# A change to a kernel

A Trainium2 kernel in raw Bass. Each change is traced through the code before it is run; then its result is given, and at the end why.

## The inputs

From the reference program:

~~~python
kernel_name = 'mk_decoder_preln_d1_seqx_r4_2f26c4'
~~~

The reference program's inputs, by name, type and shape:

~~~text
x: float32 [1, 2048, 256]
ctx_1024: float32 [1, 1601, 256]
L0_attn_W_qkv: float32 [256, 768]
L0_attn_b_qkv: float32 [768]
L0_attn_ln_w: float32 [256]
L0_attn_ln_b: float32 [256]
L0_xattn_Wq: float32 [256, 256]
L0_xattn_bq: float32 [256]
L0_xattn_Wk: float32 [256, 256]
L0_xattn_bk: float32 [256]
L0_xattn_Wv: float32 [256, 256]
L0_xattn_bv: float32 [256]
L0_xattn_Wo: float32 [256, 256]
L0_xattn_bo: float32 [256]
L0_ffn_Wq: float32 [256, 256]
L0_ffn_bq: float32 [256]
L0_ffn_Wk: float32 [256, 256]
L0_ffn_bk: float32 [256]
L0_ffn_Wv: float32 [256, 256]
L0_ffn_bv: float32 [256]
L0_ffn_Wo: float32 [256, 256]
L0_ffn_bo: float32 [256]
L0_ffn_router_w: float32 [256, 1]
L0_ffn_router_b: float32 [1]
L0_ffn_W1: float32 [4, 256, 1024]
L0_ffn_b1: float32 [4, 1024]
L0_ffn_W2: float32 [4, 1024, 256]
L0_ffn_b2: float32 [4, 256]
L0_ffn_ln1_g: float32 [256]
L0_ffn_ln1_b: float32 [256]
L0_ffn_ln2_g: float32 [256]
L0_ffn_ln2_b: float32 [256]
~~~

## The kernel

This version passes the check below. Parts that the changes do not touch are left out, as marked.

~~~python
import concourse.bass as bass
from concourse import mybir
from contextlib import ExitStack
def decoder_layer_kernel(nc, io, out):
    fp32, fp16, i32 = mybir.dt.float32, mybir.dt.float16, mybir.dt.int32
    ALU = mybir.AluOpType
    ACT = mybir.ActivationFunctionType
    AX = mybir.AxisListType
    P = 128
    T, C = io["x"].shape[1:]
    S_CTX = io["ctx_1024"].shape[1]
    NT = T // P
    KC = C // P
    GRP = 4
    NG = NT // GRP
    QG = GRP * P
# ... lines 17 to 19 left out
    H, D = 16, C // 16
    SLOT = 64
    MROW = 3 * D
# ... lines 23 to 25 left out
    with ctx:
# ... lines 27 to 32 left out
        k_op = sb("k_op", [P, H // 2, T], fp16)
        v_aug = sb("v_aug", [P, NT, H, 2 * D])
        q_arena = sb("q_arena", [P, NT * H * SLOT // 2])
# ... lines 36 to 42 left out
        ROWS = ["xattn_bq", "xattn_bk", "xattn_bv", "xattn_bo", "ffn_bq", "ffn_bk", "ffn_bv", "ffn_bo",
                "ffn_router_w", "ffn_ln1_g", "ffn_ln1_b", "ffn_ln2_g", "ffn_ln2_b"]
        rows = sb("rows", [P, len(ROWS), C])
        def row(name, n=1):
            i = ROWS.index(name)
            return rows[:, i:i + n, :].rearrange("p n c -> p (n c)")
        ident = sb("ident", [P, P])
        ident16 = sb("ident16", [P, P], fp16)
# ... lines 51 to 55 left out
        E, F = io["L0_ffn_W1"].shape[0], io["L0_ffn_W1"].shape[2]
# ... lines 57 to 70 left out
        q_op = q_arena[:, :].bitcast(fp16).rearrange("p (a t) -> p a t", a=H // 2)
        q_tok = sb("q_tok", [P, 2, H, SLOT], fp16)
# ... lines 73 to 81 left out
        xT = carve(p_arena, 512, 2, KC, P)
        s_pair = [ctx.enter_context(nc.psum_tensor(f"s_pair{i}", [P, 1024], fp32)) for i in range(2)]
        singles = [ctx.enter_context(nc.psum_tensor(f"bank{i}", [P, 512], fp32)) for i in range(4, 8)]
        def bank(i):
            return s_pair[i // 2][:, (i % 2) * 512:(i % 2 + 1) * 512] if i < 4 else singles[i - 4][:, :]
# ... lines 87 to 101 left out
        def tile_at(t, stage, n):
            if isinstance(t, int) and not 0 <= t - stage < n:
                return None
            return t - stage
        def some(t, least=1):
            return not isinstance(t, int) or t >= least
# ... lines 108 to 113 left out
        def norm_apply(dve, i, ring, source, dest, steps, count, roots):
# ... lines 115 to 117 left out
            dve.tensor_scalar(dest, source, mean_var[:, ring, 0:1], rstd[:, ring:ring + 1],
                              ALU.subtract, ALU.mult).then_inc(steps, 1)
        def band_tensor(pe):
# ... lines 121 to 123 left out
            def tick(t, r):
                if (i := tile_at(t, 3, NT)) is not None:
                    pe.wait_ge(s["band_st"], i + 1)
                    if some(i):
                        pe.wait_ge(s["band_out"], 5 * i)
                    q, prev = (r - 3) % 4, (r - 4) % 4
                    pe.matmul(bank(7)[:, 0:C], band_st[:, q % 2, 0:P], band_v[:, q, :], start=True, stop=False)
                    pe.matmul(bank(7)[:, 0:C], band_st[:, q % 2, P:2 * P], band_v[:, prev, :],
                              start=False, stop=True).then_inc(s["band_av"], 1)
                if (i := tile_at(t, 2, NT)) is not None:
                    pe.wait_ge(s["band_qkv"], 2 * i + 2)
                    if some(i):
                        pe.wait_ge(s["band_st"], i)
                    q, prev = (r - 2) % 4, (r - 3) % 4
                    for part, keys in ((0, q), (1, prev)):
                        for k in range(KC):
                            last = pe.matmul(bank(6)[:, part * P:(part + 1) * P], band_qk[:, keys, KC + k, :],
                                             band_qk[:, q, k, :], start=k == 0, stop=k == KC - 1)
                    last.then_inc(s["band_s"], 1)
                if (i := tile_at(t, 1, NT)) is not None:
                    pe.wait_ge(s["band_xT"], i + 1)
                    if some(i - 1):
                        pe.wait_ge(s["band_qkv"], 2 * (i - 1))
                    q = (r - 1) % 2
                    for f in range(4):
                        for k in range(KC):
                            pe.matmul(bank(2 + q)[:, f * P:(f + 1) * P], w_band[:, k, f * P:(f + 1) * P], xT[:, q, k, :],
                                      start=k == 0, stop=k == KC - 1)
                    for k in range(KC):
                        last = pe.matmul(bank(4 + q)[:, 0:C], xT[:, q, k, :], w_band[:, k, 2 * C:3 * C],
                                         start=k == 0, stop=k == KC - 1)
                    last.then_inc(s["band_qkv_ps"], 1)
                if (i := tile_at(t, 0, NT)) is not None:
                    pe.wait_ge(s["band_ln"], 4 * i + 4)
                    if some(i - 1):
                        pe.wait_ge(s["band_xT"], i - 1)
                    q = r % 2
                    for k in range(KC):
                        last = pe.transpose(bank(q)[:, k * P:(k + 1) * P], xin[:, q, k * P:(k + 1) * P], ident[:, :])
                    last.then_inc(s["band_xT_ps"], 1)
            ticks(pe, NT, 3, tick)
        def band_scalar(act):
            act.wait_ge(s["const"], 1)
            def tick(t, r):
                if (i := tile_at(t, 3, NT)) is not None:
                    norm_root(act, 2 + (r - 3) % 2, s["band_out"], 5 * i, s["band_root"])
                if (i := tile_at(t, 0, NT)) is not None:
                    norm_root(act, r % 2, s["band_ln"], 4 * i, s["band_ln_root"])
                    act.wait_ge(s["band_xT_ps"], i + 1)
                    if some(i - 1):
                        act.wait_ge(s["band_qkv_ps"], i - 1)
                    act.activation(xT[:, r % 2, :, :], bank(r % 2)[:, 0:C].rearrange("p (k t) -> p k t", k=KC),
                                   ACT.Copy).then_inc(s["band_xT"], 1)
            ticks(act, NT, 3, tick)
        def band_vector(dve):
# ... lines 179 to 181 left out
            def tick(t, r):
                if isinstance(t, int) and t == GRP - 1:
                    dve.wait_ge(s["ld_x"], 16)
                o = bank(7)[:, 0:C]
# ... lines 186 to 194 left out
                if (i := tile_at(t, 2, NT)) is not None:
                    dve.wait_ge(s["band_s"], i + 1)
                    if some(i - 1):
                        dve.wait_ge(s["band_av"], i - 1)
                    dve.tensor_tensor(band_st[:, (r - 2) % 2, :], bank(6)[:, 0:2 * P], band_mask[:, :],
# ... lines 200 to 204 left out
                if (i := tile_at(t, 3, NT)) is not None:
# ... lines 206 to 213 left out
                    dve.scalar_tensor_tensor(x_sb[:, i, :], band_tmp[:, q3, :], rstd[:, ring:ring + 1], x_sb[:, i, :],
                                             ALU.mult, ALU.add).then_inc(s["band_out"], 1)
                if (i := tile_at(t, 0, NT)) is not None:
                    if some(i - 1):
                        dve.wait_ge(s["band_xT_ps"], i - 1)
                    norm_apply(dve, i, r % 2, x_sb[:, i, :], xin[:, r % 2, :], s["band_ln"], 4 * i, s["band_ln_root"])
                if (i := tile_at(t, 1, NT)) is not None:
                    q = (r - 1) % 4
                    dve.wait_ge(s["band_qkv_ps"], i + 1)
                    dve.tensor_tensor(band_qk[:, q, :, :], bank(2 + q % 2).rearrange("p (f t) -> p f t", f=4),
                                      bqk_col[:, :].unsqueeze(2).broadcast_to([P, 4, P]), ALU.add).then_inc(s["band_qkv"], 1)
                    dve.tensor_tensor(band_v[:, q, :], bank(4 + q % 2)[:, 0:C], band_rows[:, 0, :],
                                      ALU.add).then_inc(s["band_qkv"], 1)
            ticks(dve, NT, 3, tick)
        def band_gpsimd(pool):
            pool.wait_ge(s["ld_band"], 16 * 5)
            def tick(t, r):
                if (i := tile_at(t, 1, NT)) is not None:
                    pool.wait_ge(s["band_ln"], 4 * i + 4)
                    pool.tensor_tensor(x_sb[:, i, :], x_sb[:, i, :], band_rows[:, 2, :], ALU.add).then_inc(s["band_xb"], 1)
            ticks(pool, NT, 1, tick)
        def weights_tensor(pe):
# ... lines 236 to 238 left out
            for w in range(4):
                for k in range(KC):
                    for o in range(KC):
                        last = pe.transpose(bank(w)[:, k * C + o * P:k * C + (o + 1) * P],
                                            w_xraw[:, w, o, k * P:(k + 1) * P], ident[:, :])
                last.then_inc(s["xw_ps"], 1)
        def weights_scalar(act):
            for w, dest in enumerate((w_xq[:, :, :], w_xkv[:, :, 0:C], w_xkv[:, :, C:2 * C], w_xo[:, :, :])):
                act.wait_ge(s["xw_ps"], w + 1)
                act.activation(dest, bank(w).rearrange("p (k n) -> p k n", k=KC), ACT.Copy).then_inc(s["xw"], 1)
        HEAD = 6
        qk32 = carve(p_arena, 1024, 2, 2 * C)
        k_tok = carve(p_arena, 2048, 2, H * SLOT // 2)
        k_tok = k_tok.rearrange("p a b -> p (a b)").bitcast(fp16).rearrange("p (a h s) -> p a h s", h=H, s=SLOT)
        at_in = carve(p_arena, 3072, 2, C)
        aT = carve(p_arena, 3584, 2, KC, P)
        class Stage:
            def __init__(self, name, tiles, weights, width, bias, has_q, has_kv, front=None, loaded=None, beside=False):
                self.name, self.tiles, self.weights, self.width = name, tiles, weights, width
# ... lines 258 to 264 stand in the diff
                self.xT_bank, self.proj_banks = (0, (1, 5)) if beside else (2, (3, 4))
            def rows(self, t):
                return CTX_LAST if self.loaded and isinstance(t, int) and t == NCT - 1 else P
# ... lines 268 to 294 stand in the diff
                    if some(i - 1):
# ... lines 296 to 302 stand in the diff
                    last.then_inc(z["proj"], 1)
                if (i := tile_at(t, f + 1, n)) is not None:
                    q, m = (r - f - 1) % 2, st.rows(i)
                    if st.loaded:
                        pe.wait_ge(z[f"in{q}"], 16 * half(i, r - f - 1) + 16)
                    else:
                        pe.wait_ge(z["ln"], 4 * i + 4)
                    if some(i):
                        pe.wait_ge(z["xT"], i)
                    for k in range(KC):
                        last = pe.transpose(bank(st.xT_bank)[:, k * P:k * P + m], st.xin[0:m, q, k * P:(k + 1) * P], ident[0:m, 0:m])
                    last.then_inc(z["xT_ps"], 1)
                if st.front and (i := tile_at(t, 1, n)) is not None:
                    pe.wait_ge(z["aT"], i + 1)
                    if some(i):
                        pe.wait_ge(z["res"], i)
                    for k in range(KC):
                        last = pe.matmul(bank(1)[:, 0:C], aT[:, (r - 1) % 2, k, :], st.front[:, k, :],
                                         start=k == 0, stop=k == KC - 1)
                    last.then_inc(z["o_ps"], 1)
                if st.front and (i := tile_at(t, 0, n)) is not None:
                    pe.wait_ge(z["at"], i + 1)
                    if some(i):
                        pe.wait_ge(z["aT"], i)
# ... lines 327 to 347 stand in the diff
                    if some(i - 1):
                        act.wait_ge(z["proj"], i - 1)
                    act.activation(st.xT[:, q, :, 0:m], bank(st.xT_bank)[:, 0:C].rearrange("p (k t) -> p k t", k=KC)[:, :, 0:m],
                                   ACT.Copy).then_inc(z["xT"], 1)
                if st.front and (i := tile_at(t, 0, n)) is not None:
                    act.wait_ge(z["aT_ps"], i + 1)
                    if some(i - 1):
                        act.wait_ge(z["o_ps"], i - 1)
                    act.activation(aT[:, r % 2, :, :], bank(0)[:, 0:C].rearrange("p (k t) -> p k t", k=KC),
                                   ACT.Copy).then_inc(z["aT"], 1)
                if (i := tile_at(t, f + 2, n)) is not None:
                    q, m = (r - f - 2) % 2, st.rows(i)
                    act.wait_ge(z["hi"], i + 1)
                    if st.has_q:
                        last = act.activation(q_tok[0:m, q, :, D:2 * D], q_tok[0:m, q, :, 0:D], ACT.Copy)
                    if st.has_kv:
                        last = act.activation(k_tok[0:m, q, :, 2 * D:3 * D], k_tok[0:m, q, :, 0:D], ACT.Copy)
# ... lines 365 to 370 stand in the diff
            ck = C if st.has_q else 0
            first = C * (st.has_q + st.has_kv)
            def tick(t, r):
                i, b = tile_at(t, f + 2, n), None if st.loaded else tile_at(t, f, n)
                if i is not None:
                    q, m = (r - f - 2) % 2, st.rows(i)
                    dve.wait_ge(z["proj"], i + 1)
                    dve.tensor_tensor(st.qk[0:m, q, 0:first], bank(st.proj_banks[q])[0:m, 0:first], row(st.bias, first // C)[0:m, :],
                                      ALU.add).then_inc(z["sum"], 1)
                if st.front and b is not None:
                    dve.wait_ge(z["o_ps"], b + 1)
                    dve.wait_ge(z["res_bias"], b + 1)
# ... lines 383 to 393 stand in the diff
                if i is not None:
                    dve.wait_ge(z["sum"], i + 1)
                    parts = []
                    if st.has_q:
                        if some(i - 1):
                            dve.wait_ge(z["qT"], i - 1)
                        parts.append((q_tok[0:m, q, :, :], 2 * D, st.qk[0:m, q, 0:C].rearrange("p (h d) -> p h d", h=H)))
                    if st.has_kv:
                        if some(i - 1):
                            dve.wait_ge(z["kT"], i - 1)
                        parts.append((k_tok[0:m, q, :, :], D, st.qk[0:m, q, ck:ck + C].rearrange("p (h d) -> p h d", h=H)))
                    for op, _, full in parts:
                        last = dve.tensor_copy(op[:, :, 0:D], full)
                    last.then_inc(z["hi"], 1)
                    dve.wait_ge(z["hi"], i + 1)
                    for op, lo, full in parts:
                        last = dve.tensor_tensor(op[:, :, lo:lo + D], full, op[:, :, 0:D], ALU.subtract)
                    last.then_inc(z["split"], 1)
                if not st.loaded and (i := tile_at(t, f, n)) is not None:
                    norm_aggr(dve, (r - f) % 2, z["ln"])
                    if some(i - 1):
                        dve.wait_ge(z["xT_ps"], i - 1)
                        if st.front:
                            dve.wait_ge(z["kept"], i - 1)
                    norm_apply(dve, i, (r - f) % 2, x_sb[:, i, :], st.xin[:, (r - f) % 2, :], z["ln"], 4 * i, z["root"])
            return tick
        def stage_gpsimd(pool, st):
            z, f, n = st.s, st.f, st.tiles
            def tick(t, r):
                if st.front and (i := tile_at(t, 0, n)) is not None:
                    if some(i - 1):
                        pool.wait_ge(z["aT_ps"], i - 1)
                    pool.tensor_tensor(x_sb[:, i, :], x_sb[:, i, :], row("xattn_bo"), ALU.add).then_inc(z["res_bias"], 1)
                    pool.tensor_copy(at_in[:, r % 2, :], attn_tok[:, i, :]).then_inc(z["at"], 1)
                if st.front and (i := tile_at(t, f + 1, n)) is not None:
                    pool.wait_ge(z["ln"], 4 * i + 4)
                    pool.tensor_tensor(src_sb[:, i, :], st.xin[:, (r - f - 1) % 2, :], row("ffn_bo"), ALU.add).then_inc(z["kept"], 1)
            ticks(pool, n, f + 3, tick, HEAD, 2)
        def half(i, r):
            return i // 2 if isinstance(i, int) else (i - r % 2) // 2
        def stage_sync(sp, st):
            z, n = st.s, st.tiles
            def tick(t, r):
                m = st.rows(t)
                if some(t - 1):
                    sp.wait_ge(z["xT_ps"], t - 1)
                sp.dma_start(xin[0:m, r % 2, :], st.loaded[bass.ds(t * P, m), :]).then_inc(z[f"in{r % 2}"], 16)
            ticks(sp, n, 0, tick, HEAD, 2)
        ctx_kv = Stage("ctx", NCT, w_xkv, 2 * C, "xattn_bk", has_q=False, has_kv=True, loaded=io["ctx_1024"][0])
        cross_q = Stage("xq", NT, w_xq, C, "xattn_bq", has_q=True, has_kv=False, beside=True)
        self_qkv = Stage("self", NT, w_fqkv, 3 * C, "ffn_bq", has_q=True, has_kv=True, front=w_xo)
# ... lines 445 to 453 left out
        BLOCKS = 4 * NG
        ITEMS = 32
        LEAD = 12
        RESULT_AT = 3
        nm_part = sb("nm_part", [P, 2, GRP, 4, 2])
        nm = sb("nm", [P, 2, GRP, 32], fp16)
        nm_T = sb("nm_T", [P, 2, GRP, 32], fp16)
        o_sb = sb("o_sb", [P, QG])
        rden = sb("rden", [P, GRP * 4])
        prob = carve(p_arena, 0, 8, QG)
        m_tile, score_bank, o_bank = s_pair, [bank(i) for i in range(4, 7)], bank(7)
        class Attention:
            def __init__(self, name, keys):
                self.tiles = [(i, min(P, keys - i * P)) for i in range(-(-keys // P))]
                self.n = len(self.tiles)
                self.width = -(-keys // 4)
# ... lines 470 to 493 stand in the diff
                b, (a, c, qt), slot = n // ITEMS, at.item(n), at.item_slot[n]
                if part == 0 and slot >= 2:
                    pe.wait_ge(z["m_free"], slot - 1)
                rows, pair, at_q = slice(SLOT * (a % 2), SLOT * (a % 2) + MROW), b % 4 * 2 + a // 2, b // 4 * QG + qt * P
                k0 = at.starts[2 * c + part]
                last = pe.matmul(m_tile[slot % 2][:, part * 512:part * 512 + at.width], q_op[rows, pair, at_q:at_q + P],
                                 k_op[rows, pair, k0:k0 + at.width], start=True, stop=True, tile_position=(SLOT * (a % 2), 0))
                if part == 1:
                    last.then_inc(z["m_ready"], 1)
            def score(b, kt, i):
                m, k, a = at.tiles[kt][1], 4 * (at.n * b + kt) + i, at.heads_at(b, kt)[i]
                if kt == 0 and i == 0:
                    pe.wait_ge(z["q_max"], 16 * 16 * (b + 1))
                if k >= 3:
                    pe.wait_ge(z["exp"], k - 2)
                rows, pair = slice(SLOT * (a % 2), SLOT * (a % 2) + MROW + 1), b % 4 * 2 + a // 2
                pe.matmul(score_bank[k % 3][0:m, :], k_op[rows, pair, kt * P:kt * P + m], q_op[rows, pair, b // 4 * QG:(b // 4 + 1) * QG],
                          start=True, stop=True, tile_position=(SLOT * (a % 2), 0)).then_inc(z["score"], 1)
            def sums(b, kt):
                m, unit = at.tiles[kt][1], at.n * b + kt
                pe.wait_ge(z["exp"], 4 * (unit + 1))
                if kt == 0 and b:
                    pe.wait_ge(z["o_sb"], b)
                for i, a in enumerate(at.heads_at(b, kt)):
                    last = pe.matmul(o_bank[32 * a:32 * a + 32, :], v_aug[0:m, kt, b % 4 * 4 + a, :],
                                     prob[0:m, (4 * unit + i) % 8, :], start=kt == 0, stop=kt == at.n - 1, tile_position=(0, 32 * a))
                last.then_inc(z["pv"], 1)
            def turn_sums(b):
                slot = at.result_slot[b]
                pe.wait_ge(z["m_free"], slot - 1)
                pe.wait_ge(z["o_sb"], b + 1)
# ... lines 525 to 549 stand in the diff
        def attention_scalar(act, at):
            z = at.s
            def read_sums(b):
                act.wait_ge(z["pv"], at.n * (b + 1))
                if b:
                    act.wait_ge(z["m_ready"], at.result_slot[b - 1] + 1)
                act.activation(o_sb[:, :], o_bank, ACT.Copy).then_inc(z["o_sb"], 1)
            for b in range(BLOCKS):
                for kt, m in at.tiles:
                    unit = at.n * b + kt
                    for i in range(4):
                        k = 4 * unit + i
                        act.wait_ge(z["score"], k + 1)
                        if i == 0 and unit >= 2:
                            act.wait_ge(z["pv"], unit - 1)
                        act.activation(prob[0:m, k % 8, :], score_bank[k % 3][0:m, :], ACT.Exp, scale=SCALE).then_inc(z["exp"], 1)
                    if kt == 0 and b:
                        read_sums(b - 1)
            read_sums(BLOCKS - 1)
        def attention_vector(dve, at):
            z = at.s
            def maximum(n):
                b, (a, c, qt), slot = n // ITEMS, at.item(n), at.item_slot[n]
                dve.wait_ge(z["m_ready"], slot + 1)
                dve.tensor_reduce(nm_part[:, b % 2, qt, a, c:c + 1],
                                  m_tile[slot % 2][:, :].rearrange("p (h k) -> p h k", h=2)[:, :, 0:at.width],
                                  AX.XY, ALU.max, negate=True).then_inc(z["m_free"], 1)
                if n % ITEMS == ITEMS - 1:
                    dve.wait_ge(z["m_free"], slot + 1)
                    dve.tensor_reduce(nm[:, b % 2, :, 0:4], nm_part[:, b % 2, :, :, :], AX.X, ALU.min).then_inc(z["nm"], 1)
                    dve.wait_ge(z["nm"], b + 1)
                    if b >= 2:
                        dve.wait_ge(z["q_max"], 16 * 16 * (b - 1))
                    dve.transpose(nm_T[:, b % 2, :, :].rearrange("p q r -> p (q r)"),
                                  nm[:, b % 2, :, :].rearrange("p q r -> p (q r)")).then_inc(z["nm_T"], 1)
            def result(b):
                slot = at.result_slot[b]
                turned = m_tile[slot % 2][:, 0:512].rearrange("p (q a d) -> p q a d", q=GRP, a=4)
                by_q = rden[:, :].rearrange("p (q a) -> p q a", a=4)
                dve.wait_ge(z["m_ready"], slot + 1)
                if b:
                    dve.wait_ge(z["m_free"], at.result_slot[b - 1] + 1)
                dve.reciprocal(by_q, turned[:, :, :, D]).then_inc(z["recip"], 1)
                dve.wait_ge(z["recip"], b + 1)
# ... lines 594 to 606 stand in the diff
            z = at.s
            for b in range(BLOCKS):
                sp.wait_ge(z["nm_T"], b + 1)
                for a in range(4):
                    for qt in range(GRP):
                        row, at_q = SLOT * (a % 2) + MROW, b // 4 * QG + qt * P
                        sp.dma_start(q_op[row:row + 1, b % 4 * 2 + a // 2, at_q:at_q + P].rearrange("p (i r) -> p i r", i=4),
                                     nm_T[a:P:32, b % 2, qt, :]).then_inc(z["q_max"], 16)
        cross = Attention("cross", S_CTX)
        selfa = Attention("selfa", T)
        post = sems(*("post_" + n for n in ("at", "aT_ps", "aT", "o_ps", "ln", "root", "norm", "apply", "product", "key")))
        post_sum = band_tmp
        product = xin
        key = carve(p_arena, 1024, NT)
        def post_gpsimd(pool):
            pool.wait_ge(selfa.s["m_free"], selfa.slots)
            def tick(t, r):
                if (i := tile_at(t, 0, NT)) is not None:
                    if some(i - 1):
                        pool.wait_ge(post["post_aT_ps"], i - 1)
                    pool.tensor_copy(at_in[:, r % 2, :], attn_tok[:, i, :]).then_inc(post["post_at"], 1)
                if (i := tile_at(t, 3, NT)) is not None:
                    pool.wait_ge(post["post_norm"], i + 1)
                    if some(i - 1):
# ... lines 631 to 633 left out
        def post_tensor(pe):
            z = post
            def tick(t, r):
                if (i := tile_at(t, 1, NT)) is not None:
                    pe.wait_ge(z["post_aT"], i + 1)
                    if some(i - 1):
                        pe.wait_ge(z["post_ln"], 3 * (i - 1) - 2)
                    for k in range(KC):
                        last = pe.matmul(bank(1 + (r - 1) % 2)[:, 0:C], aT[:, (r - 1) % 2, k, :], w_fo[:, k, :], start=k == 0, stop=k == KC - 1)
                    last.then_inc(z["post_o_ps"], 1)
                if (i := tile_at(t, 0, NT)) is not None:
                    pe.wait_ge(z["post_at"], i + 1)
                    if some(i):
                        pe.wait_ge(z["post_aT"], i)
                    for k in range(KC):
                        last = pe.transpose(bank(0)[:, k * P:(k + 1) * P], at_in[:, r % 2, k * P:(k + 1) * P], ident[:, :])
                    last.then_inc(z["post_aT_ps"], 1)
            ticks(pe, NT, 2, tick, HEAD, 2)
        def post_scalar(act):
            z = post
            def tick(t, r):
                if (i := tile_at(t, 0, NT)) is not None:
                    act.wait_ge(z["post_aT_ps"], i + 1)
                    if some(i - 1):
                        act.wait_ge(z["post_o_ps"], i - 1)
                    act.activation(aT[:, r % 2, :, :], bank(0)[:, 0:C].rearrange("p (k t) -> p k t", k=KC),
                                   ACT.Copy).then_inc(z["post_aT"], 1)
                if (i := tile_at(t, 4, NT)) is not None:
                    act.wait_ge(z["post_product"], i + 1)
                    act.activation(product[:, (r - 4) % 2, :], product[:, (r - 4) % 2, :], ACT.Copy,
                                   accum_out=key[:, bass.ds(i, 1)]).then_inc(z["post_key"], 1)
# ... lines 665 to 669 left out
        def post_vector(dve):
            z = post
            def tick(t, r):
                i, b = tile_at(t, 1, NT), tile_at(t, 2, NT)
                q, p = (r - 1) % 2, (r - 2) % 2
                if i is not None:
                    if some(i - 1):
                        dve.wait_ge(z["post_norm"], i - 1)
                    dve.wait_ge(z["post_o_ps"], i + 1)
                    dve.tensor_tensor(post_sum[:, q, :], bank(1 + q)[:, 0:C], src_sb[:, i, :], ALU.add).then_inc(z["post_ln"], 1)
# ... lines 680 to 687 left out
                if b is not None:
# ... lines 689 to 691 left out
                    dve.scalar_tensor_tensor(src_sb[:, b, :], post_sum[:, p, :], rstd[:, p:p + 1], row("ffn_ln1_b"),
                                             ALU.mult, ALU.add).then_inc(z["post_norm"], 1)
# ... lines 694 to 698 left out
        moe = sems(*("moe_" + n for n in ("weights", "consts", "const_f", "route", "rank_ps", "count_ps", "token_ps",
                                          "rows_stored", "in0", "in1", "res0", "res1", "xT_ps", "xT", "w1", "w2", "b1", "h_ps", "relu",
                                          "y_ps", "kept", "apply", "stored0", "stored1", "ln", "root", "xb")))
# ... lines 702 to 704 left out
        w1_sb = k_op[:, :, :].rearrange("p a b -> p (a b)").bitcast(fp32)
# ... lines 706 to 716 left out
        before_token, ones = (band_mask[:, i * P // 2:(i + 1) * P // 2].bitcast(fp16) for i in range(2))
# ... lines 718 to 726 left out
        chosen = small(E * NT // 2).bitcast(fp16).rearrange("p (e t) -> p e t", t=NT)
        place = small(E, NT)
        counts, full, first = small(E), small(E, NT), small(E)
        tiles_of, place_f = small(E), small(NT)
        after, slot_f = small(NS, E), small(NS)
        slot_expert = small(NS).bitcast(i32)
        dest, place_in, place_tile = (small(NT).bitcast(i32) for _ in range(3))
        place_in_f, place_tile_f = small(NT), small(NT)
        in_tile, of_token = small(NT, NS), small(NT * NS // 2).bitcast(fp16).rearrange("p (t s) -> p t s", s=NS)
        in_row = carve(p_arena, 2560, NT * P // 2).bitcast(fp16).rearrange("p (t r) -> p t r", r=P)
# ... lines 737 to 741 left out
        place_ps, count_ps, token_ps = bank(5)[:, 0:E * NT], bank(6)[:, 0:E * NT], bank(7)[:, 0:NS]
        def by_tile(rows):
            return rows.rearrange("(t p) c -> p t c", p=P)
# ... lines 745 to 760 left out
        def moe_constants(pool):
# ... lines 762 to 769 left out
            pool.wait_ge(self_qkv.s["ln"], 4 * NT)
            pool.tensor_tensor(x_sb[:, :, :], x_sb[:, :, :], row("ffn_ln2_b").unsqueeze(1).broadcast_to([P, NT, C]),
                               ALU.add).then_inc(moe["moe_xb"], 1)
        def moe_gpsimd(pool):
# ... lines 774 to 776 left out
            for t in range(NS + 4):
                if t < NS:
# ... lines 779 to 781 left out
                    pool.indirect_dma_start(out=xs_in[:, t % 2, :], out_offset=None, in_=x_rows,
                                            in_offset=bass.IndirectOffsetOnAxis(ap=gather_row[:, t:t + 1], axis=0)
                                            ).then_inc(z[f"moe_in{t % 2}"], 16)
                if 0 <= (i := t - 3) < NS:
                    if i >= 2:
                        pool.wait_ge(z["moe_apply"], 3 * (i - 1))
                    pool.indirect_dma_start(out=res_in[:, i % 2, :], out_offset=None, in_=res_rows,
                                            in_offset=bass.IndirectOffsetOnAxis(ap=gather_row[:, i:i + 1], axis=0)
                                            ).then_inc(z[f"moe_res{i % 2}"], 16)
                if 0 <= (i := t - 4) < NS:
                    pool.wait_ge(z["moe_apply"], 3 * i + 3)
                    pool.indirect_dma_start(out=out[0], in_=y_out[:, i % 2, :], in_offset=None,
                                            out_offset=bass.IndirectOffsetOnAxis(ap=scatter_row[:, i:i + 1], axis=0),
                                            bounds_check=T - 1, oob_is_err=False).then_inc(z[f"moe_stored{i % 2}"], 16)
        def moe_tensor(pe):
# ... lines 797 to 810 left out
            def tick(t, r):
                if (i := tile_at(t, 2, NS)) is not None:
# ... lines 813 to 815 left out
                    if some(i - 1):
                        pe.wait_ge(z["moe_relu"], FC * (i - 1))
                    for c in range(FC):
                        for k in range(KC):
                            last = pe.matmul(bank(2 * q + c // 4)[:, (c % 4) * P:(c % 4 + 1) * P], w1_use[:, k, c * P:(c + 1) * P],
                                             xsT[:, q, k, :], start=k == 0, stop=k == KC - 1)
                        last.then_inc(z["moe_h_ps"], 1)
                if (i := tile_at(t, 1, NS)) is not None:
                    q = (r - 1) % 2
                    pe.wait_ge(z[f"moe_in{q}"], 16 * half(i, r - 1) + 16)
                    if some(i - 1):
                        pe.wait_ge(z["moe_xT"], i - 1)
                    for k in range(KC):
                        last = pe.transpose(bank(4 + 3 * q)[:, k * P:(k + 1) * P], xs_in[:, q, k * P:(k + 1) * P], ident[:, :])
# ... lines 830 to 840 left out
        def moe_scalar(act):
# ... lines 842 to 845 left out
            def tick(t, r):
# ... lines 847 to 856 left out
                if (i := tile_at(t, 1, NS)) is not None:
                    act.activation(w1_use.rearrange("p k f -> p (k f)"), w1_sb[:, bass.ds(e * WIDE, WIDE)], ACT.Copy).then_inc(z["moe_w1"], 1)
                    if some(i):
                        act.wait_ge(z["moe_relu"], FC * i)
                    act.activation(b1_use[:, :], b1_col[:, :, :].rearrange("p e c -> p (e c)")[:, bass.ds(e * FC, FC)],
                                   ACT.Copy).then_inc(z["moe_b1"], 1)
# ... lines 863 to 868 left out
        def moe_vector(dve):
# ... lines 870 to 873 left out
            dve.memset(first[:, 0:1], 0.0).then_inc(z["moe_const_f"], 1)
# ... lines 875 to 879 left out
            dve.tensor_scalar(key, key, router_bias[:, :], None, ALU.add).then_inc(z["moe_route"], 1)
# ... lines 881 to 897 left out
            dve.tensor_reduce(counts, count_ps.rearrange(by_expert, t=NT), AX.X, ALU.add).then_inc(z["moe_route"], 1)
# ... lines 899 to 901 left out
            dve.tensor_reduce(tiles_of, full, AX.X, ALU.add).then_inc(z["moe_route"], 1)
            for e in range(1, E):
                dve.wait_ge(z["moe_route"], 11 + e)
                dve.tensor_tensor(first[:, e:e + 1], first[:, e - 1:e], tiles_of[:, e - 1:e], ALU.add).then_inc(z["moe_route"], 1)
            dve.wait_ge(z["moe_route"], 11 + E)
            dve.wait_ge(z["moe_rank_ps"], 1)
            dve.scalar_tensor_tensor(place, spread(first, NT), float(P), place_ps.rearrange(by_expert, t=NT),
                                     ALU.mult, ALU.add).then_inc(z["moe_route"], 1)
# ... lines 910 to 912 left out
            dve.tensor_reduce(place_f, place.rearrange("p e t -> p t e"), AX.X, ALU.add).then_inc(z["moe_route"], 1)
            dve.wait_ge(z["moe_route"], 14 + E)
            dve.tensor_copy(dest, place_f).then_inc(z["moe_route"], 1)
            dve.wait_ge(z["moe_route"], 15 + E)
            dve.tensor_scalar(place_in, dest, P - 1, None, ALU.bitwise_and).then_inc(z["moe_route"], 1)
            dve.tensor_scalar(place_tile, dest, P.bit_length() - 1, None, ALU.logical_shift_right).then_inc(z["moe_route"], 1)
# ... lines 919 to 928 left out
            dve.tensor_tensor(after, spread(ids_f[:, 0:NS], E), along(first, NS), ALU.is_ge).then_inc(z["moe_route"], 1)
            dve.wait_ge(z["moe_route"], 23 + E)
            dve.tensor_reduce(slot_f, after[:, :, 1:E], AX.X, ALU.add).then_inc(z["moe_route"], 1)
# ... lines 932 to 936 left out
            dve.tensor_tensor(token_f, token_ps, empty, ALU.add).then_inc(z["moe_route"], 1)
            dve.wait_ge(z["moe_route"], 27 + E)
            dve.tensor_scalar(gather_f, token_f, -1.0, float(T - 1), ALU.add, ALU.min).then_inc(z["moe_route"], 1)
            dve.tensor_scalar(token_f, token_f, -1.0, None, ALU.add).then_inc(z["moe_route"], 1)
# ... lines 941 to 946 left out
            def tick(t, r):
# ... lines 948 to 951 left out
                if (i := tile_at(t, 1, NS)) is not None:
                    dve.wait_ge(z["moe_xT_ps"], i + 1)
                    dve.tensor_copy(xsT[:, (r - 1) % 2, :, :], bank(4 + 3 * ((r - 1) % 2))[:, 0:C].rearrange("p (k t) -> p k t", k=KC)).then_inc(z["moe_xT"], 1)
                if (i := tile_at(t, 4, NS)) is not None:
# ... lines 956 to 961 left out
                    dve.wait_ge(z[f"moe_res{q}"], 16 * half(i, r) + 16)
                    dve.scalar_tensor_tensor(y_out[:, q, :], y_out[:, q, :], rstd[:, q:q + 1], res_in[:, q, :],
                                             ALU.mult, ALU.add).then_inc(z["moe_apply"], 1)
                if (i := tile_at(t, 3, NS)) is not None:
# ... lines 966 to 968 left out
                    if some(i - 1):
                        dve.wait_ge(z[f"moe_stored{q}"], 16 * half(i - 2, r - 3) + 16)
                    dve.tensor_tensor(y_out[:, q, :], bank(5 + q)[:, 0:C], x_kept[:, q, :], ALU.add).then_inc(z["moe_ln"], 1)
# ... lines 972 to 974 left out
                if (b := tile_at(t, 1, NS)) is not None:
                    dve.tensor_tensor(x_kept[:, (r - 1) % 2, :], xs_in[:, (r - 1) % 2, :], b2_rows[:, bass.ds(expert_of[1] * C, C)],
                                      ALU.add).then_inc(z["moe_kept"], 1)
                if i is not None:
                    dve.bn_aggr(mean_var[:, q, :], stat6[:, q, :]).then_inc(z["moe_ln"], 1)
                if (i := tile_at(t, 2, NS)) is not None:
                    dve.tensor_copy(w2_use.rearrange("p c n -> p (c n)"), w2_sb[:, bass.ds(expert_of[2] * WIDE, WIDE)]).then_inc(z["moe_w2"], 1)
# ... lines 982 to 1011 left out
        def _(pool):
            pool.memset(eps_col[:, :], EPS).then_inc(s["const"], 1)
            pool.memset(ident[:, :], 0.0).then_inc(s["const_zero"], 1)
            pool.memset(ident16[:, :], 0.0).then_inc(s["const_zero"], 1)
# ... lines 1016 to 1028 left out
            for q in range(2):
                pool.memset(k_tok[:, q, :, MROW:SLOT], 0.0).then_inc(s["k_const"], 1)
            pool.wait_ge(s["k_const"], 2)
            for q in range(2):
                pool.memset(k_tok[:, q, :, MROW:MROW + 1], 1.0).then_inc(s["k_const"], 1)
            pool.memset(q_tok[:, :, :, MROW:SLOT], 0.0).then_inc(s["q_const"], 1)
# ... lines 1035 to 1037 left out
            for q in range(2):
                pool.memset(k_tok[:, q, :, MROW:SLOT], 0.0).then_inc(s["k_const"], 1)
            pool.wait_ge(s["k_const"], 6)
            for q in range(2):
                pool.memset(k_tok[:, q, :, MROW:MROW + 1], 1.0).then_inc(s["k_const"], 1)
# ... lines 1043 to 1047 left out
        def _(pe):
# ... lines 1049 to 1056 left out
            pe.wait_ge(cross_q.s["qop"], NT)
            pe.wait_ge(s["v_const"], 2)
            pe.wait_ge(ctx_kv.s["kop"], NCT)
# ... lines 1060 to 1064 left out
            pe.wait_ge(self_qkv.s["kop"], NT)
            pe.wait_ge(self_qkv.s["qop"], NT)
# ... lines 1067 to 1113 left out
~~~

## The check

Each version is built for the chip and then run in the instruction-level simulator with its race detector on. The run must end, and the outputs must be finite and agree with the reference within bounds. A version can fail by a data race, a semaphore race, a deadlock, NaN or inf, wrong values, a read of memory that it has not written, or a refusal by the build. The simulator fills memory that was never written with NaN and refuses most reads of bytes that still belong to an earlier tile.

## Change 1, to the kernel above

~~~diff
--- before.py
+++ after.py
@@ -258,7 +258,7 @@
                 self.bias, self.has_q, self.has_kv, self.front, self.loaded = bias, has_q, has_kv, front, loaded
                 self.f = 1 if front else 0
                 self.s = {n: ctx.enter_context(nc.semaphore(f"{name}_{n}")) for n in (
-                    "in0", "in1", "ln", "root", "xT_ps", "xT", "proj", "sum", "hi", "split", "copy", "kT", "kop", "qT", "qop",
+                    "in0", "in1", "ln", "root", "xT_ps", "xT", "proj", "sum", "v", "hi", "split", "copy", "kT", "kop", "qT", "qop",
                     "at", "aT_ps", "aT", "o_ps", "kept", "res", "res_bias")}
                 self.xin, self.xT = (at_in, aT) if beside else (xin, xT)
                 self.qk = qk32[:, :, C:2 * C] if beside else qk32
@@ -268,27 +268,6 @@
         def stage_tensor(pe, st):
             z, f, n = st.s, st.f, st.tiles
             def tick(t, r):
-                if st.has_kv and (i := tile_at(t, f + 3, n)) is not None:
-                    q, m = (r - f - 3) % 2, st.rows(i)
-                    pe.wait_ge(z["split"], i + 1)
-                    pe.wait_ge(z["copy"], i + 1)
-                    if some(i):
-                        pe.wait_ge(z["kop"], i)
-                    for pair in range(H // 2):
-                        last = pe.transpose(bank(6).bitcast(fp16)[:, pair * P:pair * P + m],
-                                            k_tok[0:m, q, 2 * pair:2 * pair + 2, :].rearrange("p h s -> p (h s)"),
-                                            ident16[0:m, 0:m])
-                    last.then_inc(z["kT"], 1)
-                if st.has_q and (i := tile_at(t, f + 3, n)) is not None:
-                    q = (r - f - 3) % 2
-                    pe.wait_ge(z["split"], i + 1)
-                    pe.wait_ge(z["copy"], i + 1)
-                    if some(i):
-                        pe.wait_ge(z["qop"], i)
-                    for pair in range(H // 2):
-                        last = pe.transpose(bank(7).bitcast(fp16)[:, pair * P:(pair + 1) * P],
-                                            q_tok[:, q, 2 * pair:2 * pair + 2, :].rearrange("p h s -> p (h s)"), ident16[:, :])
-                    last.then_inc(z["qT"], 1)
                 if (i := tile_at(t, f + 2, n)) is not None:
                     q, m = (r - f - 2) % 2, st.rows(i)
                     pe.wait_ge(z["xT"], i + 1)
@@ -296,7 +275,9 @@
                         pe.wait_ge(z["split"], i - 1)
                     for at in range(0, st.width, 512):
                         w = min(512, st.width - at)
-                        dest = bank(st.proj_banks[q])[0:m, 0:w] if at == 0 else bank(5)[0:m, q * C:q * C + w]
+                        dest = bank(st.proj_banks[q] if at == 0 else 5)[0:m, 0:w]
+                        if at and some(i):
+                            pe.wait_ge(z["v"], i)
                         for k in range(KC):
                             last = pe.matmul(dest, st.xT[:, q, k, 0:m], st.weights[:, k, at:at + w],
                                              start=k == 0, stop=k == KC - 1)
@@ -327,21 +308,31 @@
                     for k in range(KC):
                         last = pe.transpose(bank(0)[:, k * P:(k + 1) * P], at_in[:, r % 2, k * P:(k + 1) * P], ident[:, :])
                     last.then_inc(z["aT_ps"], 1)
+                if st.has_kv and (i := tile_at(t, f + 3, n)) is not None:
+                    q, m = (r - f - 3) % 2, st.rows(i)
+                    pe.wait_ge(z["split"], i + 1)
+                    pe.wait_ge(z["copy"], i + 1)
+                    if some(i):
+                        pe.wait_ge(z["kop"], i)
+                    for pair in range(H // 2):
+                        last = pe.transpose(bank(6).bitcast(fp16)[:, pair * P:pair * P + m],
+                                            k_tok[0:m, q, 2 * pair:2 * pair + 2, :].rearrange("p h s -> p (h s)"),
+                                            ident16[0:m, 0:m])
+                    last.then_inc(z["kT"], 1)
+                if st.has_q and (i := tile_at(t, f + 3, n)) is not None:
+                    q = (r - f - 3) % 2
+                    pe.wait_ge(z["split"], i + 1)
+                    pe.wait_ge(z["copy"], i + 1)
+                    if some(i):
+                        pe.wait_ge(z["qop"], i)
+                    for pair in range(H // 2):
+                        last = pe.transpose(bank(7).bitcast(fp16)[:, pair * P:(pair + 1) * P],
+                                            q_tok[:, q, 2 * pair:2 * pair + 2, :].rearrange("p h s -> p (h s)"), ident16[:, :])
+                    last.then_inc(z["qT"], 1)
             return tick
         def stage_scalar(act, st):
             z, f, n = st.s, st.f, st.tiles
             def tick(t, r):
-                if st.has_kv and (i := tile_at(t, f + 3, n)) is not None:
-                    m = st.rows(i)
-                    act.wait_ge(z["kT"], i + 1)
-                    act.activation(k_op[:, :, bass.ds(i * P, m)],
-                                   bank(6).bitcast(fp16).rearrange("p (h t) -> p h t", t=P)[:, :, 0:m],
-                                   ACT.Copy).then_inc(z["kop"], 1)
-                if st.has_q and (i := tile_at(t, f + 3, n)) is not None:
-                    act.wait_ge(z["qT"], i + 1)
-                    act.activation(q_op[:, :, bass.ds(i * P, P)],
-                                   bank(7).bitcast(fp16).rearrange("p (h t) -> p h t", t=P),
-                                   ACT.Copy).then_inc(z["qop"], 1)
                 if (i := tile_at(t, f + 1, n)) is not None:
                     q, m = (r - f - 1) % 2, st.rows(i)
                     act.wait_ge(z["xT_ps"], i + 1)
@@ -365,6 +356,17 @@
                     last.then_inc(z["copy"], 1)
                 if not st.loaded and (i := tile_at(t, f, n)) is not None:
                     norm_root(act, (r - f) % 2, z["ln"], 4 * i, z["root"])
+                if st.has_kv and (i := tile_at(t, f + 3, n)) is not None:
+                    m = st.rows(i)
+                    act.wait_ge(z["kT"], i + 1)
+                    act.activation(k_op[:, :, bass.ds(i * P, m)],
+                                   bank(6).bitcast(fp16).rearrange("p (h t) -> p h t", t=P)[:, :, 0:m],
+                                   ACT.Copy).then_inc(z["kop"], 1)
+                if st.has_q and (i := tile_at(t, f + 3, n)) is not None:
+                    act.wait_ge(z["qT"], i + 1)
+                    act.activation(q_op[:, :, bass.ds(i * P, P)],
+                                   bank(7).bitcast(fp16).rearrange("p (h t) -> p h t", t=P),
+                                   ACT.Copy).then_inc(z["qop"], 1)
             return tick
         def stage_vector(dve, st):
             z, f, n = st.s, st.f, st.tiles
@@ -383,11 +385,11 @@
                     dve.tensor_tensor(x_sb[:, b, :], bank(1)[:, 0:C], x_sb[:, b, :], ALU.add).then_inc(z["res"], 1)
                     dve.wait_ge(z["res"], b + 1)
                 if i is not None and st.has_kv:
-                    v_ps = bank(5)[0:m, q * C:(q + 1) * C] if first == 2 * C else bank(st.proj_banks[q])[0:m, C:2 * C]
+                    v_ps = bank(5)[0:m, 0:C] if first == 2 * C else bank(st.proj_banks[q])[0:m, C:2 * C]
                     dve.tensor_tensor(v_aug[0:m, i, :, 0:D], v_ps.rearrange("p (h d) -> p h d", h=H),
                                       row(st.bias, 3)[0:m, first:first + C].rearrange("p (h d) -> p h d", h=H)
                                       if st.has_q else row(st.bias, 2)[0:m, C:2 * C].rearrange("p (h d) -> p h d", h=H),
-                                      ALU.add)
+                                      ALU.add).then_inc(z["v"], 1)
                 if b is not None:
                     dve.bn_stats(stat6[:, (r - f) % 2, :], x_sb[:, b, :]).then_inc(z["ln"], 1)
                     dve.wait_ge(z["ln"], 4 * b + 1)
@@ -470,24 +472,32 @@
                 self.starts = [min(i * self.width, keys - self.width) for i in range(4)]
                 self.s = {n: ctx.enter_context(nc.semaphore(f"{name}_{n}")) for n in (
                     "m_ready", "m_free", "nm", "nm_T", "q_max", "score", "exp", "pv", "o_sb", "recip")}
-                self.item_slot, self.result_slot, at = {n: n for n in range(ITEMS)}, {}, ITEMS
+                self.item_slot, self.result_slot, at = {n: n for n in range(ITEMS + LEAD)}, {}, ITEMS + LEAD
                 for b in range(BLOCKS):
                     for kt in range(self.n):
                         for n in self.items_at(b, kt):
                             self.item_slot[n], at = at, at + 1
-                        if kt == RESULT_AT and b:
+                        if self.result_after(b, kt):
                             self.result_slot[b - 1], at = at, at + 1
                 self.result_slot[BLOCKS - 1] = at
                 self.slots = at + 1
+            def parts_at(self, b, kt):
+                low, high = (min(2 * (ITEMS + LEAD) + 2 * ITEMS * (self.n * b + k) // self.n, 2 * ITEMS * BLOCKS) for k in (kt, kt + 1))
+                return range(low, high)
             def items_at(self, b, kt):
-                low, high = (ITEMS * (b + 1) + (LEAD if b else 0), ITEMS * (b + 2) + LEAD)
-                low, high = min(low, ITEMS * BLOCKS), min(high, ITEMS * BLOCKS)
-                return range(low + (high - low) * kt // self.n, low + (high - low) * (kt + 1) // self.n)
+                parts = self.parts_at(b, kt)
+                return range(parts.start // 2, parts.stop // 2)
+            def result_after(self, b, kt):
+                whole = [k for k in range(RESULT_AT, self.n) if self.parts_at(b, k).stop % 2 == 0]
+                return b > 0 and kt == whole[0]
             def item(self, n):
                 return (1, 0, 3, 2)[n % 4], n // 4 % 2, n % ITEMS // 8
             def heads_at(self, b, kt):
-                first = self.items_at(b, kt)
-                return (1, 3, 0, 2) if first and self.item(first[0])[0] % 2 == 0 else (0, 2, 1, 3)
+                halves = [self.item(p // 2)[0] % 2 for p in self.parts_at(b, kt)][:4]
+                if sorted(halves) != [0, 0, 1, 1]:
+                    halves = [1, 1, 0, 0]
+                free = {0: [0, 2], 1: [1, 3]}
+                return tuple(free[1 - h].pop(0) for h in halves)
         def attention_tensor(pe, at):
             z = at.s
             def maximum(n, part):
@@ -525,25 +535,22 @@
                 for q in range(GRP):
                     last = pe.transpose(m_tile[slot % 2][:, q * P:(q + 1) * P], o_sb[:, q * P:(q + 1) * P], ident[:, :])
                 last.then_inc(z["m_ready"], 1)
-            for n in range(ITEMS):
-                maximum(n, 0)
-                maximum(n, 1)
+            for part in range(2 * (ITEMS + LEAD)):
+                maximum(part // 2, part % 2)
             for b in range(BLOCKS):
                 for kt in range(at.n):
-                    items = at.items_at(b, kt)
-                    for half in range(2):
-                        for i in range(2):
-                            score(b, kt, 2 * half + i)
-                            if half < len(items):
-                                maximum(items[half], i)
+                    parts = at.parts_at(b, kt)
+                    for i in range(4):
+                        score(b, kt, i)
+                        if i < len(parts):
+                            maximum(parts[i] // 2, parts[i] % 2)
                     if kt:
                         sums(b, kt - 1)
                     elif b:
                         sums(b - 1, at.n - 1)
-                    for n in items[2:]:
-                        maximum(n, 0)
-                        maximum(n, 1)
-                    if kt == RESULT_AT and b:
+                    for part in parts[4:]:
+                        maximum(part // 2, part % 2)
+                    if at.result_after(b, kt):
                         turn_sums(b - 1)
             sums(BLOCKS - 1, at.n - 1)
             turn_sums(BLOCKS - 1)
@@ -594,13 +601,13 @@
                 dve.tensor_tensor(attn_tok[:, b // 4 * GRP:(b // 4 + 1) * GRP, b % 4 * 4 * D:(b % 4 + 1) * 4 * D]
                                   .rearrange("p q (a d) -> p q a d", a=4),
                                   turned[:, :, :, 0:D], by_q.unsqueeze(3).broadcast_to([P, GRP, 4, D]), ALU.mult).then_inc(z["m_free"], 1)
-            for n in range(ITEMS):
+            for n in range(ITEMS + LEAD):
                 maximum(n)
             for b in range(BLOCKS):
                 for kt in range(at.n):
                     for n in at.items_at(b, kt):
                         maximum(n)
-                    if kt == RESULT_AT and b:
+                    if at.result_after(b, kt):
                         result(b - 1)
             result(BLOCKS - 1)
         def attention_sync(sp, at):
~~~

### Trace

**Step 1. The hunks in order.**
- Hunk 1: a semaphore "v" is added to each Stage (three instances).
- Hunk 2: in `stage_tensor`, the kT/qT transposes (banks 6 and 7, offset f+3) leave the top of the tick.
- Hunk 3: the third 256-column block goes to `bank(5)[0:m, 0:w]` for both parities, after `wait_ge(z["v"], i)`.
- Hunk 4: the transposes reappear at the tick's end.
- Hunk 5: in `stage_scalar`, the k_op and q_op evacuations move to the tick's end.
- Hunk 6: `v_ps` reads bank 5 at 0:C, and the add to v_aug increments "v".
- Hunk 7: `item_slot` starts with 44 items. `parts_at` and `result_after` are new, and `items_at` and `heads_at` are rewritten.
- Hunk 8: the PE attention loop runs on parts.
- Hunk 9: the DVE attention loop starts with 44 items and uses `result_after`.

**Step 2. Shapes and bank 5.** `bank(2 + q)` holds four P-blocks of w_band, and the next block starts at 2*C, so C = 256, KC = 2, D = 16, MROW = 48. Widths are ctx 512, xq 256, self 768. Only self has a second trip (at = 512, w = 256), so only self uses bank 5 for V. Does xq collide there, with `proj_banks = (1, 5)`? ctx, the possible neighbour, has one trip on banks 3/4, and its `first` is 256, so it reads V from its own projection bank. xq has no kv. No sharing arises.

**Step 3. Is the single V region protected?** Self tile 0 issues no v wait. Tile 1 waits v >= 1, raised by the add that read tile 0. Tile 5 waits v >= 5, which means tiles 0 to 4 have been read. The last tile waits NT-1. The increment sits on the reading DVE instruction, so it fires at completion. The read itself stands behind `dve.wait_ge(z["proj"], i + 1)`, and `proj` rises on the last matmul of the at loop, after the bank 5 block. Each KC group runs from start=True to stop=True before the next one opens, so clearing the bank's bits cannot hurt another open group. PE writes and DVE reads of bank 5 therefore alternate. In the symbolic trips `some(i)` is true and i is an expression, as in the other waits.

**Step 4. Does the v wait close a cycle?** At tick t, PE projects tile t-f-2 and needs v(t-f-3), issued by DVE in tick t-1. Before that add, DVE tick t-1 needs proj, o_ps and res_bias, and the first two are issued in PE tick t-1. PE's o_ps needs aT from ScalarE tick t-1 (for tile t-1) and res from the previous DVE tick. ScalarE tick t-1 reaches aT before its copy. Every arrow goes to an earlier tick or an earlier place in the same tick.

**Step 5. Moved transposes.** kT for tile t-f-3 waits split and copy of that tile, both issued in tick t-1, and kop of the tile before, which ScalarE now issues at the end of tick t-1. ScalarE's kop at the end of tick t waits on PE's end of tick t. Could ScalarE be stuck there while an earlier PE instruction needs it? PE tick t needs xT(t-f-2) from ScalarE tick t-1, plus aT from tick t-1, both issued earlier. Nothing PE runs in tick t waits on ScalarE's tick t+1. DVE's norm_apply needs root, and norm_root stands before kop.

**Step 6. Buffer reuse after the move.** DVE overwrites k_tok slot q for tile i after `wait_ge(z["kT"], i - 1)`, so tile i-2 has been transposed. PE did that at the end of tick t-1, with no dependence on DVE tick t. q_tok is the same with qT. Banks 6 and 7 are rewritten only after kop and qop >= i. The projection bank for tile i waits split >= i-1, and split follows both the sum and the V add on DVE. PE's later waits on kop and qop NT still stand over the chain kT, split.

**Step 7. v_aug.** The operand widths are unchanged: 256 columns as (h d). One increment is added to an instruction that had none.

**Step 8. parts_at by hand.** BLOCKS = 4*NG = B, and n is the number of key tiles. Before the loop PE issues parts 0..87. At (0,0), low = 88. With n = 16, (0,0) is 88..91 and (0,15) ends at 152, which is where (1,0) starts. With n = 8 a step has eight parts. Block B-1 starts at 88+64(B-1) = 64B+24, clamped to 64B, so it is empty. Block B-2 issues the last 40 parts. Each part occurs exactly once.

**Step 9. Odd boundaries.** Suppose n does not divide 64, say n = 9: 64/9 floors to 7, so (0,0) is 88..94 and item 47 is split. `items_at` gives range(44, 47), then item 47 goes to the next step, where its second part is issued. Thus DVE and item_slot follow the completion of part 1. Could a result take a slot between the halves? `result_after` demands an even stop, so none lies between. Does such a kt always exist? At kt = n-1 the stop is 88+64(b+1), even, or clamped to 64B, also even. `whole` is nonempty for n >= 4. PE, DVE and `__init__` share this function.

**Step 10. Slot counts.** Slots: 44 + (32B-44) items, plus B results, equals `slots`, the value post_gpsimd waits for on m_free. PE's m_ready and DVE's m_free rise in slot order. Slot 43 waits m_free >= 42, so slot 41, the last user of m_tile[1], is free. turn_sums waits slot-1 likewise.

**Step 11. Lead and q_max.** score(b,0,0) needs the maxima of block b, parts below 64b+64. For b up to B-2 PE has issued 88+64b by then, 24 parts beyond; for b = B-1 it has issued all 64B. For b = 0, the 44 items include 0..31. DVE at item 31 reduces nm and transposes, and SP's 16 DMAs give 256. At item 95 (b = 2) DVE waits q_max 256, block 0's DMAs, which need only nm_T >= 1. No cycle forms. nm_part slot b%2 is reused on the same engine after the reduce and DVE's wait for nm >= b+1 that follows it.

**Step 12. Results and o_sb.** read_sums(b) waits m_ready for result_slot[b-1], from turn_sums(b-1), issued within block b at kt <= n-1. ScalarE reaches read_sums(b) after step (b+1,0). sums(b,0) waits o_sb >= b, raised after the exps of (b,0), whose scores PE has already issued.

**Step 13. heads_at.** Parts give halves [1,1,0,0], [0,0,1,1], or in split cases [1,0,0,1] or [0,1,1,0]. Each sorts to two and two, otherwise the default applies. The pops return all four heads once, e.g. (0,2,1,3). Score, sums and prob index (4*unit+i)%8 use the same order. The skill's "TensorE: Matmul & The Clock Gate" page lets different row groups run together. Its PSUM page forbids two row tiles in one bank at once. Scores use banks 4 to 6, maxima 0 to 3. Reuse is behind exp or m_free, so no pair meets.

**Step 14. Semaphores and names.** Three more semaphores: stages 69, attention 20, post 10, moe 27, the rest partly unseen. 126 plus those leaves about 130 of 256. The local `half` is gone and nothing printed in attention_tensor needs it.

**Step 15. Weighing.** No fault was found. The riskiest new access is the single V region of bank 5, closed by `pe.wait_ge(z["v"], i)` with the increment on the reading add. Next is the split item, closed by the even-stop test. The tick driver and phase waits are left out. The forecast is that the version passes.

Verdict before the run: it passes the check (chance of passing: 88 in 100).

### Result

The version passed the check. It also gave the right result on a Trainium2 chip.

## Why change 1 passed

A near version failed with a data race:

~~~text
PsumBankConflict: PSUM bank conflict (core 0): DVE READ(bank5) and the earlier PE WRITE(bank5) both use PSUM bank 5, partitions 0-31, and nothing orders them: the earlier instruction is PE instruction #3430 and engine DVE is only synchronized with PE instructions through #3424.
Prior Instruction I-6336 :  PE Matmult out=[dt.float32@bank5_set+256:[[512, 128], [1, 256]]] in=[dt.float32@w_fqkv_set+1280:[[1536, 128], [1, 256]], dt.float32@p_arena_set+896:[[4096, 128], [1, 128]]] start_tensor_calc=False stop_tensor_calc=True tile_size=(128, 128) tile_position=(0, 0)  update:S[self_proj]++1
[cut]
~~~

From that version to this one:

~~~diff
--- before.py
+++ after.py
@@ -259,5 +259,5 @@
                 self.f = 1 if front else 0
                 self.s = {n: ctx.enter_context(nc.semaphore(f"{name}_{n}")) for n in (
-                    "in0", "in1", "ln", "root", "xT_ps", "xT", "proj", "sum", "hi", "split", "copy", "kT", "kop", "qT", "qop",
+                    "in0", "in1", "ln", "root", "xT_ps", "xT", "proj", "sum", "v", "hi", "split", "copy", "kT", "kop", "qT", "qop",
                     "at", "aT_ps", "aT", "o_ps", "kept", "res", "res_bias")}
                 self.xin, self.xT = (at_in, aT) if beside else (xin, xT)
@@ -276,5 +276,7 @@
                     for at in range(0, st.width, 512):
                         w = min(512, st.width - at)
-                        dest = bank(st.proj_banks[q])[0:m, 0:w] if at == 0 else bank(5)[0:m, q * C:q * C + w]
+                        dest = bank(st.proj_banks[q] if at == 0 else 5)[0:m, 0:w]
+                        if at and some(i):
+                            pe.wait_ge(z["v"], i)
                         for k in range(KC):
                             last = pe.matmul(dest, st.xT[:, q, k, 0:m], st.weights[:, k, at:at + w],
@@ -384,9 +386,9 @@
                     dve.wait_ge(z["res"], b + 1)
                 if i is not None and st.has_kv:
-                    v_ps = bank(5)[0:m, q * C:(q + 1) * C] if first == 2 * C else bank(st.proj_banks[q])[0:m, C:2 * C]
+                    v_ps = bank(5)[0:m, 0:C] if first == 2 * C else bank(st.proj_banks[q])[0:m, C:2 * C]
                     dve.tensor_tensor(v_aug[0:m, i, :, 0:D], v_ps.rearrange("p (h d) -> p h d", h=H),
                                       row(st.bias, 3)[0:m, first:first + C].rearrange("p (h d) -> p h d", h=H)
                                       if st.has_q else row(st.bias, 2)[0:m, C:2 * C].rearrange("p (h d) -> p h d", h=H),
-                                      ALU.add)
+                                      ALU.add).then_inc(z["v"], 1)
                 if b is not None:
                     dve.bn_stats(stat6[:, (r - f) % 2, :], x_sb[:, b, :]).then_inc(z["ln"], 1)
~~~

The easiest place to break was PSUM bank 5, where the self stage puts V. The old kernel kept two halves of that bank for alternate tiles. Its transposes stood at the top of the PE tick, so `pe.wait_ge(z["split"], i + 1)` for the preceding tile came before the projection. DVE issues `split` after that tile's V read, so the read had ended.

Change 1 moves those transposes to the tick's end. The remaining projection wait, `split >= i - 1`, covers only tiles through i-2. Different halves do not help: the Trainium skill's PSUM page says a different address in the same bank and quadrant still collides. That page and the message give the deciding rule.

The near version has `q * C`. The message names PE write `bank5_set+256`, the odd half, updating `self_proj`, against a DVE read of bank 5. DVE is synchronized only through #3424, while the write is #3430. The reader is likely the V add of the preceding even tile; the DVE instruction is not printed in full.

The passing version puts `pe.wait_ge(z["v"], i)` before each bank-5 block after tile 0's, and the reading add carries `.then_inc(z["v"], 1)`. Both engines now alternate on the bank, and one region suffices. The version also gave the right result on the chip.

The trace in hindsight. Step 3 decided it: `v >= i` covers the read of tile i-1, and `proj` covers the write before each read. Steps 5 and 6 followed the moved transposes but did not note that their early `split` wait used to guard bank 5.

Step 4 is false in "PE's o_ps needs aT from ScalarE tick t-1 (for tile t-1)": in tick t-1, `tile_at(t, 1, n)` gives tile t-2, whose aT ScalarE issues in tick t-2. The arrow still goes backward, so the conclusion stands. Step 14 is false in "126 plus those leaves about 130 of 256": 256 less the 126 counted is 130, the semaphores left out of the count reduce that further, and of the 256 on the core some are reserved.

The trace leaned on the left-out tick driver and phase waits. The pass settles those for this run, and the chip result agrees; other key-tile counts are not run.

To carry over. When a block of PE work moves later in a software-pipelined tick, list each wait it carried and check which later writes relied on it, counting PSUM by bank and quadrant rather than by column range.
